# A change to a kernel

A Trainium2 kernel in raw Bass. Each change is traced through the code before it is run; then its result is given, and at the end why.

## The inputs

From the reference program:

~~~python
kernel_name = 'mk_flamingo_gated_d1_seqx_r4_2a80f2'
~~~

The reference program's inputs, by name, type and shape:

~~~text
x: float32 [4, 512, 512]
itok_BxS_13_99985: int32 [4, 512]
ctx_2048: float32 [4, 512, 512]
g_xattn: float32 [1]
g_ffn: float32 [1]
L0_ffn_gate_w: float32 [2048, 512]
L0_ffn_gate_b: float32 [2048]
L0_ffn_val_w: float32 [2048, 512]
L0_ffn_val_b: float32 [2048]
L0_ffn_out_w: float32 [512, 2048]
L0_ffn_out_b: float32 [512]
~~~

## The kernel

This version passes the check below. Parts that the changes do not touch are left out, as marked.

~~~python
import concourse.bass as bass
from concourse import mybir
from contextlib import ExitStack
def gated_block(nc, x, token_ids, ctx_w, g_xattn, g_ffn, gate_w, gate_b, val_w, val_b, out_w, out_b, out):
    f32, f16, bf16 = mybir.dt.float32, mybir.dt.float16, mybir.dt.bfloat16
    i32, u32 = mybir.dt.int32, mybir.dt.uint32
    ALU, ACT, AX = mybir.AluOpType, mybir.ActivationFunctionType, mybir.AxisListType
    P = 128
    B, S, D = x.shape
    N = B * S
    E = ctx_w.shape[0]
    H = gate_w.shape[0]
    KD = D // P
    TILES = N // P
    UNITS = TILES + E - 1
    COLS = N // P
    PER_EXPERT = 25000 // E
    HC = H // D
    G = H // P
    EPS = 1e-5
    MAGIC = 12582912.0
    H_SCALE, W_SCALE, GU_SCALE = 64.0, 256.0, 4.0
    QMAX = 127.0
    CEIL = MAGIC * P
    OFF = 2 * N
    XG, XT = 5, 4
    MEAN, RSTD, TOKEN, ROW = D, D + 1, D + 2, D + 3
    EARLY = 2
    BEFORE_EARLY = UNITS - 3
    W_SLOT = 8
    GAMMA_SLOT = (4, 8, 12)
    PAIRS = 3 * G // 2
# ... lines 33 to 35 left out
    x1_rows = nc.dram_tensor("x1_rows", (N, ROW), f32, kind="Internal").ap()
    ctx = ExitStack()
    with ctx:
        def sb(name, shape, dt):
            return ctx.enter_context(nc.sbuf_tensor(name, shape, dt))
        def sem(name):
            return ctx.enter_context(nc.semaphore(name))
        raw = sb("raw", [P, 3 * G, D], f32)
        raw_flat = raw[:, :, :].rearrange("p g d -> p (g d)")
        tern = sb("tern", [P, 3 * G, D], bf16)
        w_hi = sb("w_hi", [P, E * KD, D], f16)
        w_lo = sb("w_lo", [P, E * KD, D], f16)
# ... lines 48 to 51 left out
        hT_hi, hT_lo, guT_hi, guT_lo = (turned[:, i, :] for i in range(4))
# ... lines 53 to 64 left out
        mean_var = sb("mean_var", [P, 2], f32)
        rstd = sb("rstd", [P, 1], f32)
        bn6 = sb("bn6", [P, 2, 6], f32)
        halves = sb("halves", [P, 2], f32)
        magic = sb("magic", [P, 2], f32)
        gates = sb("gates", [P, 2], f32)
        tanh_g = sb("tanh_g", [P, 2], f32)
        y_scale = sb("y_scale", [P, 1], f32)
        abs_sum = sb("abs_sum", [P, PAIRS], f32)
        gam = sb("gam", [P, 3], f32)
        inv_gam = sb("inv_gam", [P, 3], f32)
        out_gam = sb("out_gam", [P, 1], f32)
        gam_sum = sb("gam_sum", [P, 3], f32)
        var_eps = sb("var_eps", [P, 2], f32)
        one = sb("one", [P, 1], f32)
        route = x1_sb[:, 0, :]
        ge = route[:, 0:3 * COLS].rearrange("p (k c) -> p k c", k=3)
        tokf = route[:, 48:64]
        ceiled = route[:, 64:68]
        raised = route[:, 68:72]
        base = route[:, 72:76]
        place = route[:, 80:144].rearrange("p (c e) -> p c e", e=E)
        place_m = route[:, 144:208].rearrange("p (c e) -> p c e", e=E)
        slot_f = route[:, 208:224]
        unit_a = route[:, 224:240]
        unit_f = route[:, 240:256]
        row_f = route[:, 256:272]
        absent = route[:, 272:272 + UNITS]
        padding = route[:, 76:80]
        shift = route[:, 300:300 + 3 * UNITS].rearrange("p (k u) -> p k u", k=3)
        place_of = route[:, 360:360 + UNITS]
# ... lines 96 to 104 left out
        def area(n, dt=f32):
            v = raw_flat[:, at[0]:at[0] + n]
            at[0] += n
            return v if dt == f32 else v.bitcast(dt)
# ... lines 109 to 121 left out
        row_at = area(XT)
        assert at[0] <= G * D * 2
        z = area(2 * H).rearrange("p (b d) -> p b d", b=2)
        z_frees = -(-at[0] // (2 * D))
        y_out = area(2 * D).rearrange("p (b d) -> p b d", b=2)
        assert at[0] <= 3 * G * D
        bank = [ctx.enter_context(nc.psum_tensor(f"bank{i}", [P, D], f32)) for i in range(8)]
        hT_ps, a_ps, guT_ps, y_ps = bank[0:4]
        wT_ps = [bank[4][:, :].bitcast(bf16), bank[5][:, :].bitcast(bf16)]
        small = bank[6]
        prefix_ps = small[:, 0:(COLS + 1) * E]
        perm_ps = small[:, 128:128 + UNITS]
        gam_ps = bank[7]
        ctx_order = (1, 2, 3, 4, 5, 7, 0, 1, 2, 3, 4, 5, 7, 2, 3, 4)
        ctx_bank = [bank[n] for n in ctx_order]
        g_ps, v_ps = bank[0:2], bank[2:4]
        ziT_ps = wT_ps
        xiT_ps = bank[6][:, :].bitcast(bf16)[:, 0:D]
        o_ps = bank[7]
        tok_loaded, gates_loaded = sem("tok_loaded"), sem("gates_loaded")
        ctx_loaded = [sem(f"ctx_loaded{e}") for e in range(E)]
        raw_loaded = [sem(f"raw_loaded{n}") for n in range(12)]
        consts_made, consts32, consts16 = sem("consts_made"), sem("consts32"), sem("consts16")
        mask_made, prefix_done, hot_made, perm_done = sem("mask_made"), sem("prefix_done"), sem("hot_made"), sem("perm_done")
        route_step, gather_ready, scatter_ready, experts_ready = (
            sem("route_step"), sem("gather_ready"), sem("scatter_ready"), sem("experts_ready"))
        row_loaded, named = [sem(f"row_loaded{n}") for n in range(XT)], sem("named")
        unit_hot_made, silu_first = sem("unit_hot_made"), sem("silu_first")
        ctxT_done, whi_made, wlo_made = sem("ctxT_done"), sem("whi_made"), sem("wlo_made")
        tanh_made, yscale_made = sem("tanh_made"), sem("yscale_made")
        gathered = [sem(f"gathered{n}") for n in range(XG)]
        scattered = [sem(f"scattered{n}") for n in range(2)]
        rstd_made = sem("rstd_made")
        unit_bn, unit_aggr, x1_bn, x1_stats, eps_added, x1_ready = (
            sem("unit_bn"), sem("unit_aggr"), sem("x1_bn"), sem("x1_stats"), sem("eps_added"), sem("x1_ready"))
        h_made, hT_done, hThi_made, hTlo_made = sem("h_made"), sem("hT_done"), sem("hThi_made"), sem("hTlo_made")
        a_done, silu_made, gu_made = sem("a_done"), sem("silu_made"), sem("gu_made")
        guT_done, guThi_made, guTlo_made = sem("guT_done"), sem("guThi_made"), sem("guTlo_made")
        y_done, x1_made = sem("y_done"), sem("x1_made")
        abs_summed, gam_done, gam_step, gam_made = sem("abs_summed"), sem("gam_done"), sem("gam_step"), sem("gam_made")
        rounded, signed, wT_done, wT_kept = sem("rounded"), sem("signed"), sem("wT_done"), sem("wT_kept")
        bias_loaded = sem("bias_loaded")
        x1_loaded = [sem(f"x1_loaded{n}") for n in range(XT)]
        xn_made, x_step, xs_made, xq_made, xi_made, xiT_done, xiT_kept = (
            sem("xn_made"), sem("x_step"), sem("xs_made"), sem("xq_made"), sem("xi_made"), sem("xiT_done"), sem("xiT_kept"))
        g_done, v_done, g_made, v_made, s_made, z_made = (
            sem("g_done"), sem("v_done"), sem("g_made"), sem("v_made"), sem("s_made"), sem("z_made"))
        zmax_made, z_step, zs_made, zq_made, zi_made, ziT_done, ziT_kept = (
            sem("zmax_made"), sem("z_step"), sem("zs_made"), *([sem(f"{name}{half}") for half in range(2)] for name in (
                "zq_made", "zi_made", "ziT_done", "ziT_kept")))
        xs2_made, zs2_made, outgam_made = sem("xs2_made"), sem("zs2_made"), sem("outgam_made")
        o_done, o_made, biased, stored = sem("o_done"), sem("o_made"), sem("biased"), [sem("stored0"), sem("stored1")]
        block = ctx.enter_context(nc.Block())
        def flat(ap):
            return ap.rearrange("p a b -> p (a b)")
        @block.sync
        def _(sp):
            sp.dma_start(tok[:, :], tok_v).then_inc(tok_loaded, 16)
            for e in range(E):
                sp.dma_start(raw[:, 2 * G + KD * e:2 * G + KD * (e + 1), :],
                             ctx_w[e, :, :].rearrange("(c p) d -> p c d", p=P)).then_inc(ctx_loaded[e], 16)
            sp.dma_start(gates[:, 0:1], g_xattn.partition_broadcast(P)).then_inc(gates_loaded, 16)
            sp.dma_start(gates[:, 1:2], g_ffn.partition_broadcast(P)).then_inc(gates_loaded, 16)
            for q in range(XG):
                sp.wait_ge(gathered[q], 16)
            for n in range(12):
                if n >= XG:
                    sp.wait_ge(gathered[n % XG], 16 * (n // XG + 1))
                m, q = n // 4, n % 4
                if m < 2:
                    w = (gate_w, val_w)[m]
                    rows = w[q * 4 * P:(q + 1) * 4 * P, :].rearrange("(g p) d -> p g d", p=P)
                    sp.dma_start(raw[:, m * G + 4 * q:m * G + 4 * q + 4, :], rows).then_inc(raw_loaded[n], 16)
                else:
                    if q == 0:
                        sp.wait_ge(ctxT_done, E * KD)
                    for k in range(KD):
                        cols = out_w[k * P:(k + 1) * P, q * 4 * P:(q + 1) * 4 * P].rearrange("p (g m) -> p g m", m=P)
                        sp.dma_start(raw[:, 2 * G + 4 * q:2 * G + 4 * q + 4, k * P:(k + 1) * P], cols).then_inc(raw_loaded[n], 16)
# ... lines 201 to 204 left out
            def stored_units(count):
                for n in range(2):
                    sp.wait_ge(scattered[n], 16 * ((count + 1 - n) // 2))
            def load_rows(t, n):
                sp.dma_start(x1_in[:, n, :], x1_rows[bass.ds(t * P, P), :]).then_inc(x1_loaded[n], 16)
            def load_tokens(t, n):
                sp.dma_start(row_at[:, n:n + 1], x1_rows[bass.ds(t * P, P), TOKEN:ROW],
                             allow_slow_non_contiguous=True).then_inc(row_loaded[n], 16)
            stored_units(BEFORE_EARLY)
            for t in range(EARLY):
# ... lines 215 to 230 left out
        def _(pool):
            nc.gpsimd.memset(one[:, :], 1.0).then_inc(consts32, 1)
            nc.gpsimd.memset(mask[:, COLS, :], 0.0).then_inc(consts16, 1)
            nc.gpsimd.memset(ones16[:, :], 1.0).then_inc(consts16, 1)
            nc.gpsimd.memset(before16[:, :], 1.0).then_inc(consts_made, 1)
            pool.wait_ge(consts_made, 1)
            nc.gpsimd.affine_select(out=before16[:, :], in_=before16[:, :], compare_op=ALU.is_gt, fill=0.0,
                                    base=0, pattern=[[1, P]], channel_multiplier=-1).then_inc(consts16, 1)
            nc.gpsimd.memset(ident32[:, :], 0.0).then_inc(consts_made, 1)
            pool.wait_ge(consts_made, 2)
            nc.gpsimd.affine_select(out=ident32[:, :], in_=ident32[:, :], compare_op=ALU.not_equal, fill=1.0,
                                    base=0, pattern=[[-1, P]], channel_multiplier=1).then_inc(consts_made, 1)
            for ap, pattern, first, step in ((iota_unit, [[P, UNITS]], 0, 0), (iota_id, [[1, COLS]], 1, COLS),
                                             (iota_place, [[P, UNITS]], 0, 1), (iota_col, [[1, P]], 0, 0)):
                nc.gpsimd.iota(ap, pattern=pattern, base=first, channel_multiplier=step,
                               allow_small_or_imprecise_dtypes=True).then_inc(consts32, 1)
            for ap, value in ((halves[:, 0:1], -0.5), (halves[:, 1:2], EPS),
                              (magic[:, 0:1], MAGIC), (magic[:, 1:2], -MAGIC), (ones32[:, :], 1.0)):
                nc.gpsimd.memset(ap, value).then_inc(consts32, 1)
            pool.wait_ge(consts_made, 3)
            nc.gpsimd.tensor_copy(ident16[:, :], ident32[:, :]).then_inc(consts16, 1)
            def gather(j):
                if j >= XG:
                    pool.wait_ge(x1_made, j - XG + 1)
                nc.gpsimd.indirect_dma_start(
                    out=xg[:, j % XG, :], out_offset=None, in_=x_rows,
                    in_offset=bass.IndirectOffsetOnAxis(ap=gather_at[:, j:j + 1], axis=0)).then_inc(gathered[j % XG], 16)
            def scatter(j):
                if j == 0:
                    pool.wait_ge(scatter_ready, 1)
                if j == BEFORE_EARLY:
                    for t in range(EARLY):
                        pool.wait_ge(x1_loaded[t], 16)
                        pool.wait_ge(row_loaded[t], 16)
                pool.wait_ge(named, j + 1)
                pool.wait_ge(x1_ready, j + 1)
                nc.gpsimd.indirect_dma_start(
                    out=x1_rows, out_offset=bass.IndirectOffsetOnAxis(ap=scatter_at[:, j:j + 1], axis=0),
# ... lines 269 to 271 left out
            def rstd_of(var, to, kind, stats, n, made):
                pool.wait_ge(stats, n + 1)
                if n:
                    pool.wait_ge(made, n)
                eps = var_eps[:, kind:kind + 1]
                nc.gpsimd.tensor_tensor(eps, var, halves[:, 1:2], ALU.add).then_inc(eps_added, 1)
                eps_adds[0] += 1
                pool.wait_ge(eps_added, eps_adds[0])
                nc.gpsimd.tensor_tensor(to, eps, halves[:, 0:1], ALU.pow).then_inc(made, 1)
            def unit_rstd(j):
                rstd_of(mean_var[:, 1:2], rstd[:, :], 0, unit_aggr, j, rstd_made)
            def x1_rstd(j):
                column = x1_sb[:, j % 2, RSTD:RSTD + 1]
                rstd_of(column, column, 1, x1_stats, j, x1_ready)
                nc.gpsimd.tensor_copy(x1_sb[:, j % 2, TOKEN:ROW].bitcast(u32), gather_at[:, j:j + 1]).then_inc(named, 1)
            def round_pair(p):
                m = p // (G // 2)
                if p % (G // 2) == 0:
                    pool.wait_ge(gam_made, m + 1)
                    for q in range(4):
                        pool.wait_ge(raw_loaded[4 * m + q], 16 if m < 2 else 16 * KD)
                w = flat(raw[:, 2 * p:2 * p + 2, :])
                nc.gpsimd.tensor_scalar(w, w, inv_gam[:, m:m + 1], magic[:, 0:1], ALU.mult, ALU.add).then_inc(rounded, 1)
            pool.wait_ge(consts32, 10)
            pool.wait_ge(gather_ready, 1)
            for j in range(XG):
                gather(j)
            for j in range(2):
                unit_rstd(j)
            for j in range(UNITS + 2):
                if j + 2 < UNITS:
                    unit_rstd(j + 2)
                if j >= 2:
                    x1_rstd(j - 2)
                    scatter(j - 2)
                if XG <= j + XG - 1 < UNITS:
                    gather(j + XG - 1)
                if W_SLOT <= j + 1 < W_SLOT + PAIRS // 2:
                    round_pair(2 * (j + 1 - W_SLOT))
                    round_pair(2 * (j + 1 - W_SLOT) + 1)
            def zi_free(u):
                for half in range(2):
                    pool.wait_ge(ziT_done[half], u)
            def unshift_z(u, half):
                pool.wait_ge(consts32, 10)
                pool.wait_ge(zq_made[half], u)
                a, b = half * H // 2, (half + 1) * H // 2
                nc.gpsimd.tensor_scalar(zi[:, a:b], zq[:, a:b], magic[:, 1:2], one[:, 0:1],
                                        ALU.add, ALU.mult).then_inc(zi_made[half], 1)
            def z_chunk(t, c):
                pool.wait_ge(s_made, HC * t + c + 1)
                pool.wait_ge(v_made, HC * t + c + 1)
                nc.gpsimd.tensor_tensor(flat(z[:, bass.ds(t % 2, 1), c * D:(c + 1) * D]), s_post[:, c % 2, :],
                                        v_pre[:, c % 2, :], ALU.mult).then_inc(z_made, 1)
            def add_bias(t):
                pool.wait_ge(xn_made, t + 1)
                v = flat(x1_in[:, bass.ds(t % XT, 1), 0:D])
                nc.gpsimd.tensor_tensor(v, v, bias_o, ALU.add).then_inc(biased, 1)
            def store(former, n):
                pool.wait_ge(consts32, 10)
                pool.wait_ge(o_made, former)
                nc.gpsimd.indirect_dma_start(
                    out=out_rows, out_offset=bass.IndirectOffsetOnAxis(ap=row_at[:, n:n + 1].bitcast(u32), axis=0),
                    in_=y_out[:, n % 2, :], in_offset=None).then_inc(stored[n % 2], 16)
            def slot(t, n, before=True, before2=True, after=True, unit=True, last=False):
                dynamic = not isinstance(t, int)
                t = pool.snap(t) if dynamic else t
                former = pool.snap(t - 1) if dynamic else t - 1
                if unit:
                    z_chunk(t, 0)
                if after and before:
                    add_bias(t + 1)
                if unit:
                    z_chunk(t, 1)
                if before2:
                    zi_free(former)
                if unit:
                    z_chunk(t, 2)
                if before:
                    unshift_z(t, 0)
                if unit and not last:
                    z_chunk(t, 3)
                if before and not last:
                    unshift_z(t, 1)
                if before2:
                    store(former, (n - 2) % XT)
            pool.wait_ge(signed, z_frees)
            slot(0, 0, before=False, before2=False)
            pool.wait_ge(z_step, 1)
            add_bias(0)
            add_bias(1)
# ... lines 363 to 365 left out
            with pool.Fori(1, TILES // XT - 1) as r:
                for n in range(XT):
                    slot(r * XT + n, n)
            for n in range(XT):
                slot(TILES - XT + n, n, after=(n < XT - 1), last=(n == XT - 1))
            store(TILES - 1, XT - 2)
            store(TILES, XT - 1)
        @block.tensor
        def _(pe):
            pe.wait_ge(consts16, 3)
            pe.wait_ge(mask_made, 1)
            mask_flat = flat(mask[:, :, :])
            nc.tensor.matmul(prefix_ps, before16[:, :], mask_flat, start=True, stop=False)
            for s in range(1, COLS + 1):
                last = nc.tensor.matmul(prefix_ps[:, s * E:], ones16[:, :], mask_flat[:, 0:(COLS + 1 - s) * E],
                                        start=False, stop=(s == COLS))
            last.then_inc(prefix_done, 1)
            def ctx_group(n):
                e, kd = n // KD, n % KD
                if n == 0:
                    pe.wait_ge(consts_made, 3)
                if kd == 0:
                    pe.wait_ge(ctx_loaded[e], 16)
                if ctx_order[n] in ctx_order[:n]:
                    former = max(i for i in range(n) if ctx_order[i] == ctx_order[n])
                    pe.wait_ge(wlo_made, former + 1)
                for c in range(KD):
                    last = nc.tensor.transpose(ctx_bank[n][:, c * P:(c + 1) * P],
                                               raw[:, 2 * G + KD * e + c, kd * P:(kd + 1) * P], ident32[:, :])
                last.then_inc(ctxT_done, 1)
            for n in range(4):
                ctx_group(n)
            pe.wait_ge(unit_hot_made, 1)
            for c in range(COLS):
                pe.wait_ge(hot_made, c + 1)
                last = nc.tensor.matmul(perm_ps, row_hot[:, c, :], unit_hot[:, 1, c, :],
                                        start=(c == 0), stop=(c == COLS - 1))
            last.then_inc(perm_done, 1)
            for n in range(4, E * KD - 2):
                ctx_group(n)
            def turn_h(j):
                pe.wait_ge(h_made, j + 1)
                for k in range(KD):
                    last = nc.tensor.transpose(hT_ps[:, k * P:(k + 1) * P], h_sb[:, k * P:(k + 1) * P], ident32[:, :])
                last.then_inc(hT_done, 1)
            def expert_of(j):
                return pe.value_load(expert_row[0:1, bass.ds(j, 1)], min_val=0, max_val=(E - 1) * KD)
            def product(acc, hi, lo, e4, wlo=None, between=None):
                for i, (a, w) in enumerate(((hi, w_hi), (lo, w_hi), (hi, w_lo))):
                    if i == 2 and wlo is not None:
                        pe.wait_ge(wlo_made, wlo)
                    if i == 1 and between is not None:
                        between()
                    for k in range(KD):
                        last = nc.tensor.matmul(acc[:, :], a[:, k * P:(k + 1) * P], flat(w[:, bass.ds(e4 + k, 1), :]),
                                                start=(k == 0 and i == 0), stop=(k == KD - 1 and i == 2))
                return last
            def turn_gu(j):
                pe.wait_ge(gu_made, j + 1)
                for k in range(KD):
                    last = nc.tensor.transpose(guT_ps[:, k * P:(k + 1) * P], gu_sb[:, k * P:(k + 1) * P], ident32[:, :])
                last.then_inc(guT_done, 1)
            def turn_pair(p, b, first=False):
                pe.wait_ge(signed, p + 1)
                if not first:
                    pe.wait_ge(wT_kept, p - 1)
                for i in range(2):
                    for k in range(KD):
                        c = i * D + k * P
                        last = nc.tensor.transpose(wT_ps[b][:, c:c + P], sign_sb[:, b, c:c + P], ident16[:, :])
                last.then_inc(wT_done, 1)
            def slot(j, before=True, unit=True, after=True, pairs=False, first_pairs=False, wlo=None):
                if before:
                    turn_gu(j - 1)
                if unit:
                    e4 = expert_of(j)
                    pe.wait_ge(hTlo_made, j + 1)
                    product(a_ps, hT_hi, hT_lo, e4, wlo).then_inc(a_done, 1)
                if after:
                    turn_h(j + 1)
                if pairs:
                    for b in range(2):
                        turn_pair(2 * (j - W_SLOT - 1) + b, b, first_pairs)
                if before:
                    e4 = expert_of(j - 1)
                    pe.wait_ge(guTlo_made, j)
                    if not (isinstance(j, int) and j == 1):
                        pe.wait_ge(x1_made, j - 1)
                    product(y_ps, guT_hi, guT_lo, e4).then_inc(y_done, 1)
            def sum_gamma(m):
                pe.wait_ge(abs_summed, G // 2 * (m + 1))
                pe.wait_ge(consts32, 10)
                if m:
                    pe.wait_ge(gam_made, m)
                of = slice(G // 2 * m, G // 2 * (m + 1))
                nc.tensor.matmul(gam_ps[:, of], ones32[:, :], abs_sum[:, of], start=True, stop=True).then_inc(gam_done, 1)
            pe.wait_ge(wlo_made, 7)
            turn_h(0)
            for n in range(E * KD - 2, E * KD):
                ctx_group(n)
            pe.wait_ge(whi_made, E * KD)
            pe.wait_ge(wlo_made, 8)
            pe.wait_ge(experts_ready, 1)
            slot(0, before=False, wlo=E * KD)
            for j in range(1, W_SLOT + 1):
                slot(j)
                if j in GAMMA_SLOT:
                    sum_gamma(GAMMA_SLOT.index(j))
            slot(W_SLOT + 1, pairs=True, first_pairs=True)
            with pe.Fori(W_SLOT + 2, GAMMA_SLOT[2] + 1) as j:
                slot(j, pairs=True)
            sum_gamma(2)
            with pe.Fori(GAMMA_SLOT[2] + 1, UNITS - 1) as j:
                slot(j, pairs=True)
            slot(UNITS - 1, after=False, pairs=True)
            def turn_x(t):
                pe.wait_ge(xi_made, t + 1)
                for k in range(KD):
                    last = nc.tensor.transpose(xiT_ps[:, k * P:(k + 1) * P], xi[:, k * P:(k + 1) * P], ident16[:, :])
                last.then_inc(xiT_done, 1)
            def gate_val(t, c, start=False, only=(0, 1)):
                n = HC * t + c
                for m in only:
                    ps, made, done = ((g_ps, g_made, g_done), (v_ps, v_made, v_done))[m]
                    if not (start and c < 2):
                        pe.wait_ge(made, n - 1)
                    for k in range(KD):
                        rhs = tern[:, m * G + c * KD:m * G + (c + 1) * KD, k * P:(k + 1) * P]
                        last = nc.tensor.matmul(ps[c % 2][:, :].rearrange("p (a b) -> p a b", b=P),
                                                flat(xiT[:, bass.ds(t % 2, 1), k * P:(k + 1) * P]), rhs, start=(k == 0), stop=(k == KD - 1))
                    last.then_inc(done, 1)
            def turn_z(t, half):
                pe.wait_ge(zi_made[half], t + 1)
                for k in range(G // 2):
                    c = half * H // 2 + k * P
                    last = nc.tensor.transpose(ziT_ps[half][:, k * P:(k + 1) * P], zi[:, c:c + P], ident16[:, :])
                last.then_inc(ziT_done[half], 1)
            def down(t, half, start=False):
                pe.wait_ge(ziT_kept[half], t + 1)
                if half == 0 and start:
                    pe.wait_ge(wT_kept, PAIRS)
                elif half == 0:
                    pe.wait_ge(o_made, t)
                for k in range(half * G // 2, (half + 1) * G // 2):
                    last = nc.tensor.matmul(o_ps[:, :], ziT[:, k, :], tern[:, 2 * G + k, :],
                                            start=(k == 0), stop=(k == G - 1))
                if half == 1:
                    last.then_inc(o_done, 1)
            def ffn_slot(t, unit=True, before=True, after=True, start=False, start_down=False):
                if unit:
                    pe.wait_ge(xiT_kept, t + 1)
# ... lines 517 to 537 left out
            pe.wait_ge(x1_made, UNITS - 1)
            product(y_ps, guT_hi, guT_lo, e4, between=lambda: turn_x(0)).then_inc(y_done, 1)
            pe.wait_ge(xiT_kept, 1)
            pe.wait_ge(wT_kept, G)
# ... lines 542 to 554 left out
            gate_val(1, 3)
            ffn_slot(2, start_down=True)
            with pe.Fori(3, TILES - 1) as t:
                ffn_slot(t)
            ffn_slot(TILES - 1, after=False)
            for t in (TILES - 2, TILES - 1):
                if t == TILES - 2:
                    turn_z(t, 0)
                    down(t, 0)
                    turn_z(t, 1)
                else:
                    turn_z(t, 0)
                    turn_z(t, 1)
                    down(t, 0)
                down(t, 1)
        @block.scalar
        def _(act):
            act.wait_ge(consts32, 1)
            nc.scalar.activation(tanh_g[:, 0:1], one[:, :], ACT.Silu).then_inc(silu_first, 1)
            def w_high(n):
                act.wait_ge(ctxT_done, n + 1)
                nc.scalar.activation(w_hi[:, n, :], ctx_bank[n][:, :], ACT.Copy, scale=W_SCALE).then_inc(whi_made, 1)
            for n in range(E * KD - 2):
                w_high(n)
            def h_hi(j):
                act.wait_ge(hT_done, j + 1)
                nc.scalar.activation(hT_hi, hT_ps[:, :], ACT.Copy, scale=H_SCALE).then_inc(hThi_made, 1)
            def silu(j):
                act.wait_ge(a_done, j + 1)
                nc.scalar.activation(gu_sb[:, :], a_ps[:, :], ACT.Silu, scale=1 / (H_SCALE * W_SCALE)).then_inc(silu_made, 1)
            def gu_hi(j):
                act.wait_ge(guT_done, j + 1)
                nc.scalar.activation(guT_hi, guT_ps[:, :], ACT.Copy, scale=GU_SCALE).then_inc(guThi_made, 1)
            def sum_abs(p):
                act.wait_ge(raw_loaded[p // 2], 16 if p < G else 16 * KD)
                if p:
                    act.wait_ge(abs_summed, p)
                nc.scalar.activation(flat(tern[:, 2 * p:2 * p + 2, :]), flat(raw[:, 2 * p:2 * p + 2, :]), ACT.Abs,
                                     accum_out=abs_sum[:, p:p + 1]).then_inc(abs_summed, 1)
            def sign_pair(p, b, first=False):
                act.wait_ge(rounded, p + 1)
                if not first:
                    act.wait_ge(wT_done, p - 1)
                nc.scalar.activation(sign_sb[:, b, :], flat(raw[:, bass.ds(2 * p, 2), :]), ACT.Sign,
                                     bias=magic[:, 1:2]).then_inc(signed, 1)
            h_hi(0)
            for n in range(E * KD - 2, E * KD):
                w_high(n)
            act.wait_ge(gates_loaded, 32)
            act.wait_ge(silu_first, 1)
            nc.scalar.activation(tanh_g[:, :], gates[:, :], ACT.Tanh).then_inc(tanh_made, 1)
            def slot(j, before=True, unit=True, after=True, sums=False, pairs=False, first_pairs=False):
                if before:
                    gu_hi(j - 1)
                if sums:
                    sum_abs(2 * j)
                    sum_abs(2 * j + 1)
                if unit:
                    silu(j)
                if after:
                    h_hi(j + 1)
                if pairs:
                    for b in range(2):
                        sign_pair(2 * (j - W_SLOT) + b, b, first_pairs)
# ... lines 619 to 623 left out
            def x_round(t):
                act.wait_ge(xs_made, t + 1)
                nc.scalar.activation(xq, xn, ACT.Identity, scale=flat(sc[:, bass.ds(t, 1), 2:3]),
                                     bias=magic[:, 0:1]).then_inc(xq_made, 1)
            def x_unshift(t, start=False):
                act.wait_ge(xq_made, t + 1)
                if not start:
                    act.wait_ge(xiT_done, t)
                nc.scalar.activation(xi, xq, ACT.Identity, bias=magic[:, 1:2]).then_inc(xi_made, 1)
            def x_keep(t):
                act.wait_ge(xiT_done, t + 1)
                nc.scalar.activation(flat(xiT[:, bass.ds(t % 2, 1), :]), xiT_ps, ACT.Copy).then_inc(xiT_kept, 1)
            def z_round(t, half, start=False):
                act.wait_ge(zs_made, t + 1)
                if not start:
                    act.wait_ge(zi_made[half], t)
                a, b = half * H // 2, (half + 1) * H // 2
                nc.scalar.activation(zq[:, a:b], flat(z[:, bass.ds(t % 2, 1), a:b]), ACT.Identity,
                                     scale=flat(sc[:, bass.ds(t, 1), 12:13]), bias=magic[:, 0:1]).then_inc(zq_made[half], 1)
            def silu_gate(t, c, start=False):
                n = HC * t + c
                act.wait_ge(g_made, n + 1)
                if not (start and c < 2):
                    act.wait_ge(z_made, n - 1)
                nc.scalar.activation(s_post[:, c % 2, :], g_pre[:, c % 2, :], ACT.Silu).then_inc(s_made, 1)
            def z_keep(t, half):
                act.wait_ge(ziT_done[half], t + 1)
                nc.scalar.activation(flat(ziT[:, half * G // 2:(half + 1) * G // 2, :]), ziT_ps[half], ACT.Copy).then_inc(ziT_kept[half], 1)
            def ffn_slot(t, unit=True, before=True, before2=True, after=True, start=False, start_z=False):
                if start_z:
                    x_round(2)
# ... lines 655 to 694 left out
        def _(dve):
            steps = [0]
            def then(ins):
                steps[0] += 1
                ins.then_inc(route_step, 1)
                dve.wait_ge(route_step, steps[0])
# ... lines 701 to 724 left out
            for c in range(COLS):
                v.tensor_scalar(row_hot[:, c, :], iota_col, row_f[:, c:c + 1], None, ALU.is_equal).then_inc(hot_made, 1)
                if c == 0:
                    then(v.tensor_tensor(unit_hot[:, 0, :, :], iota_unit.unsqueeze(1).broadcast_to([P, COLS, UNITS]),
# ... lines 729 to 734 left out
            for k in range(2, E):
                then(v.scalar_tensor_tensor(exp_f[:, k - 1, :], iota_unit, base[:, k:k + 1],
                                            exp_f[:, k - 2, :], ALU.is_ge, ALU.add))
            v.tensor_scalar(expert_row[:, :], exp_f[0:1, E - 2, :], float(KD), None, ALU.mult).then_inc(experts_ready, 1)
            def w_low(n):
                dve.wait_ge(whi_made, n + 1)
                v.scalar_tensor_tensor(w_lo[:, n, :], ctx_bank[n][:, :], W_SCALE, w_hi[:, n, :],
                                       ALU.mult, ALU.subtract).then_inc(wlo_made, 1)
            def unit_rows(j):
                return flat(xg[:, bass.ds(j % XG, 1), :])
            def norm(j):
                dve.wait_ge(rstd_made, j + 1)
                v.tensor_scalar(h_sb[:, :], unit_rows(j), mean_var[:, 0:1], rstd[:, 0:1],
                                ALU.subtract, ALU.mult).then_inc(h_made, 1)
            def unit_stats(j):
                dve.wait_ge(gathered[j % XG], j // XG * 16 + 16)
                v.bn_stats(bn6[:, 0, :], unit_rows(j)).then_inc(unit_bn, 1)
                dve.wait_ge(unit_bn, j + 1)
                if j:
                    dve.wait_ge(h_made, j)
                v.bn_aggr(mean_var[:, :], bn6[:, 0, :]).then_inc(unit_aggr, 1)
            def h_low(j):
                dve.wait_ge(hThi_made, j + 1)
                v.scalar_tensor_tensor(hT_lo, hT_ps[:, :], H_SCALE, hT_hi, ALU.mult, ALU.subtract).then_inc(hTlo_made, 1)
            def gu(j):
                dve.wait_ge(silu_made, j + 1)
                v.scalar_tensor_tensor(gu_sb[:, :], a_ps[:, :], 1 / (H_SCALE * W_SCALE), gu_sb[:, :],
                                       ALU.mult, ALU.mult).then_inc(gu_made, 1)
            def gu_low(j):
                dve.wait_ge(guThi_made, j + 1)
                v.scalar_tensor_tensor(guT_lo, guT_ps[:, :], GU_SCALE, guT_hi, ALU.mult, ALU.subtract).then_inc(guTlo_made, 1)
            def x1(j):
                dve.wait_ge(y_done, j + 1)
                if j == 0:
                    dve.wait_ge(scatter_ready, 1)
                if j >= 2:
                    dve.wait_ge(scattered[j % 2], 16 * (j // 2))
                v.scalar_tensor_tensor(x1_sb[:, j % 2, 0:D], y_ps[:, :], y_scale[:, 0:1], xg[:, j % XG, :],
                                       ALU.mult, ALU.add).then_inc(x1_made, 1)
            def x1_bn_stats(j):
                dve.wait_ge(x1_made, j + 1)
                v.bn_stats(bn6[:, 1, :], x1_sb[:, j % 2, 0:D]).then_inc(x1_bn, 1)
            def x1_aggr(j):
                dve.wait_ge(x1_bn, j + 1)
                v.bn_aggr(x1_sb[:, j % 2, MEAN:MEAN + 2], bn6[:, 1, :]).then_inc(x1_stats, 1)
            def keep_pair(p, b):
                dve.wait_ge(wT_done, p + 1)
                v.tensor_copy(flat(tern[:, 2 * p:2 * p + 2, :]), wT_ps[b]).then_inc(wT_kept, 1)
            def gamma(m):
                dve.wait_ge(gam_done, m + 1)
                v.tensor_reduce(gam_sum[:, m:m + 1], gam_ps[:, G // 2 * m:G // 2 * (m + 1)], AX.X, ALU.add).then_inc(gam_step, 1)
                dve.wait_ge(gam_step, 2 * m + 1)
                v.tensor_scalar(gam[:, m:m + 1], gam_sum[:, m:m + 1], 1 / (H * D), 1e-5, ALU.mult, ALU.max).then_inc(gam_step, 1)
                dve.wait_ge(gam_step, 2 * m + 2)
                v.reciprocal(inv_gam[:, m:m + 1], gam[:, m:m + 1]).then_inc(gam_made, 1)
            def padding_before():
                then(v.tensor_tensor(padding, ceiled, prefix_ps[:, COLS * E:(COLS + 1) * E], ALU.subtract))
                for k in range(1, E):
                    v.tensor_scalar(shift[:, k - 1, :], iota_unit, base[:, k:k + 1], padding[:, k - 1:k], ALU.is_ge, ALU.mult)
                then(v.tensor_scalar(absent, perm_ps, 0.5, float(OFF), ALU.is_lt, ALU.mult))
                then(v.tensor_tensor(place_of, iota_place, absent, ALU.add))
            def scatter_places():
                for k in range(1, E - 1):
                    then(v.tensor_tensor(place_of, place_of, shift[:, k - 1, :], ALU.subtract))
                v.tensor_tensor(scatter_at[:, :], place_of, shift[:, E - 2, :], ALU.subtract).then_inc(scatter_ready, 1)
            for n in range(6):
                w_low(n)
            unit_stats(0)
            w_low(6)
            norm(0)
            for n in range(7, 11):
                w_low(n)
            h_low(0)
            for n in range(11, E * KD):
                w_low(n)
            unit_stats(1)
            norm(1)
            dve.wait_ge(tanh_made, 1)
            v.tensor_scalar(y_scale[:, :], tanh_g[:, 0:1], 1 / (GU_SCALE * W_SCALE), None, ALU.mult).then_inc(yscale_made, 1)
            dve.wait_ge(yscale_made, 1)
            for j in range(UNITS):
                if j >= 1:
                    gu_low(j - 1)
                if j >= 2:
                    x1_aggr(j - 2)
                if j == 0:
                    unit_stats(2)
                    padding_before()
                gu(j)
# ... lines 824 to 827 left out
                if 2 < j + 2 < UNITS:
                    unit_stats(j + 2)
                if 0 <= j - W_SLOT - 1 < PAIRS // 2:
                    for b in range(2):
                        keep_pair(2 * (j - W_SLOT - 1) + b, b)
# ... lines 833 to 841 left out
            def col(t, k, w=1):
                return flat(sc[:, bass.ds(t, 1), k:k + w])
            def tile_rows(t):
                return flat(x1_in[:, bass.ds(t % XT, 1), 0:D])
            def tile_norm(t, start=False):
                if not start:
                    dve.wait_ge(xq_made, t)
                of = bass.ds(t % XT, 1)
                v.tensor_scalar(xn, tile_rows(t), flat(x1_in[:, of, MEAN:MEAN + 1]), flat(x1_in[:, of, RSTD:RSTD + 1]),
                                ALU.subtract, ALU.mult).then_inc(xn_made, 1)
            def x_max(t):
                dve.wait_ge(xn_made, t + 1)
                v.tensor_reduce(col(t, 0), xn, AX.X, ALU.max, apply_absolute_value=True).then_inc(x_step, 1)
            def x_gamma(t):
                dve.wait_ge(x_step, 2 * t + 1)
                v.tensor_scalar(col(t, 1), col(t, 0), 1e-5, 1 / QMAX, ALU.max, ALU.mult).then_inc(x_step, 1)
            def x_scales(t):
                dve.wait_ge(x_step, 2 * t + 2)
                v.reciprocal(col(t, 2), col(t, 1)).then_inc(xs_made, 1)
                v.tensor_scalar(col(t, 3, 2), gam[:, 0:2], col(t, 1), None, ALU.mult).then_inc(xs2_made, 1)
            def pre_gate(t, c, start=False):
                n = HC * t + c
                if c == 0:
                    dve.wait_ge(xs2_made, t + 1)
                dve.wait_ge(g_done, n + 1)
                if not (start and c < 2):
                    dve.wait_ge(s_made, n - 1)
                v.scalar_tensor_tensor(g_pre[:, c % 2, :], g_ps[c % 2][:, :], col(t, 3), bias_g[:, c * D:(c + 1) * D],
                                       ALU.mult, ALU.add).then_inc(g_made, 1)
            def pre_val(t, c, start=False):
                n = HC * t + c
                dve.wait_ge(v_done, n + 1)
                if not (start and c < 2):
                    dve.wait_ge(z_made, n - 1)
                v.scalar_tensor_tensor(v_pre[:, c % 2, :], v_ps[c % 2][:, :], col(t, 4), bias_v[:, c * D:(c + 1) * D],
                                       ALU.mult, ALU.add).then_inc(v_made, 1)
            def z_max(t, c):
                dve.wait_ge(z_made, HC * t + c + 1)
                v.tensor_reduce(col(t, 5 + c), flat(z[:, bass.ds(t % 2, 1), c * D:(c + 1) * D]), AX.X, ALU.max,
                                apply_absolute_value=True).then_inc(zmax_made, 1)
            def z_max_all(t):
                dve.wait_ge(zmax_made, HC * t + HC)
                v.tensor_reduce(col(t, 9), col(t, 5, 4), AX.X, ALU.max).then_inc(z_step, 1)
            def z_gamma(t):
                dve.wait_ge(z_step, 2 * t + 2)
                v.tensor_scalar(col(t, 11), col(t, 9), 1e-5, 1 / QMAX, ALU.max, ALU.mult).then_inc(z_step, 1)
            def z_scales(t):
                dve.wait_ge(z_step, 2 * t + 3)
                v.reciprocal(col(t, 12), col(t, 11)).then_inc(zs_made, 1)
                v.tensor_tensor(col(t, 13), col(t, 11), out_gam[:, 0:1], ALU.mult).then_inc(zs2_made, 1)
            def finish(t, n, tokens):
                dve.wait_ge(o_done, t + 1)
                dve.wait_ge(biased, t + 1)
                dve.wait_ge(zs2_made, t + 1)
                dve.wait_ge(row_loaded[n], tokens)
                v.scalar_tensor_tensor(flat(y_out[:, bass.ds(t % 2, 1), :]), o_ps[:, :], col(t, 13), tile_rows(t),
                                       ALU.mult, ALU.add).then_inc(o_made, 1)
# ... lines 899 to 911 left out
            dve.wait_ge(bias_loaded, 48)
            v.tensor_scalar(bias_o, bias_o, tanh_g[:, 1:2], None, ALU.mult).then_inc(z_step, 1)
            v.tensor_tensor(out_gam[:, :], gam[:, 2:3], tanh_g[:, 1:2], ALU.mult).then_inc(outgam_made, 1)
            x1_aggr(UNITS - 2)
# ... lines 916 to 920 left out
            def unshift_z(u, half):
                dve.wait_ge(zq_made[half], u)
                dve.wait_ge(ziT_done[half], u - 1)
                a, b = half * H // 2, (half + 1) * H // 2
                v.tensor_scalar(zi[:, a:b], zq[:, a:b], -MAGIC, None, ALU.add).then_inc(zi_made[half], 1)
            def ffn_slot(r, n, before=True, after=True, start=False, last=False):
                t = r * XT + n
                pre_gate(t, 0, start)
# ... lines 929 to 1001 left out
_INS = ["x", "itok_BxS_13_99985", "ctx_2048", "g_xattn", "g_ffn", "L0_ffn_gate_w", "L0_ffn_gate_b",
        "L0_ffn_val_w", "L0_ffn_val_b", "L0_ffn_out_w", "L0_ffn_out_b"]
def kernel(**inputs):
# ... lines 1005 to 1009 left out
    for name in _INS:
        a = np.ascontiguousarray(inputs[name])
        arrays[f"in_{name}"] = a
        args.append(nc.dram_tensor(f"in_{name}", a.shape, mybir.dt.from_np(a.dtype), kind="ExternalInput").ap())
    out = nc.dram_tensor("out_0", inputs["x"].shape, mybir.dt.float32, kind="ExternalOutput").ap()
# ... lines 1015 to 1017 left out
~~~

## The check

Each version is built for the chip and then run in the instruction-level simulator with its race detector on. The run must end, and the outputs must be finite and agree with the reference within bounds. A version can fail by a data race, a semaphore race, a deadlock, NaN or inf, wrong values, a read of memory that it has not written, or a refusal by the build. The simulator fills memory that was never written with NaN and refuses most reads of bytes that still belong to an earlier tile. The race detector takes semaphore waits and drains, with what follows from them, as order. Queue order serves between TensorE's matmuls and transposes, except in the row-tile case below; on another engine it does not order a compute instruction's write after an earlier compute instruction's read, whatever the distance. It also counts as data races, when nothing orders them, two engines on one PSUM bank and 32-partition quadrant, reads included; two matmuls from different row tiles of one tiling mode into one bank and quadrant; and two Pool instructions in which different Q7 cores both read or both write the same 16 partitions, the cores being counted from each operand's start partition. A wait on an engine's compute instruction covers its earlier compute instructions. Most reads of SBUF or PSUM bytes last written under another tensor's name are refused, padding included.

## Change 1, to the kernel above

~~~diff
--- before.py
+++ after.py
@@ -77,6 +77,8 @@
         gam_sum = sb("gam_sum", [P, 3], f32)
         var_eps = sb("var_eps", [P, 2], f32)
         one = sb("one", [P, 1], f32)
+        def flat_pair(buffer, p):
+            return buffer[:, 2 * p:2 * p + 2, :].rearrange("p a b -> p (a b)").bitcast(f32)
         route = x1_sb[:, 0, :]
         ge = route[:, 0:3 * COLS].rearrange("p (k c) -> p k c", k=3)
         tokf = route[:, 48:64]
@@ -134,6 +136,8 @@
         gam_ps = bank[7]
         ctx_order = (1, 2, 3, 4, 5, 7, 0, 1, 2, 3, 4, 5, 7, 2, 3, 4)
         ctx_bank = [bank[n] for n in ctx_order]
+        pool_groups = (9, 11, 13, 15)
+        w_full = {n: flat_pair(tern, PAIRS - len(pool_groups) + i) for i, n in enumerate(pool_groups)}
         g_ps, v_ps = bank[0:2], bank[2:4]
         ziT_ps = wT_ps
         xiT_ps = bank[6][:, :].bitcast(bf16)[:, 0:D]
@@ -146,6 +150,7 @@
         route_step, gather_ready, scatter_ready, experts_ready = (
             sem("route_step"), sem("gather_ready"), sem("scatter_ready"), sem("experts_ready"))
         row_loaded, named = [sem(f"row_loaded{n}") for n in range(XT)], sem("named")
+        w_full_made, wlo_pool = sem("w_full_made"), sem("wlo_pool")
         unit_hot_made, silu_first = sem("unit_hot_made"), sem("silu_first")
         ctxT_done, whi_made, wlo_made = sem("ctxT_done"), sem("whi_made"), sem("wlo_made")
         tanh_made, yscale_made = sem("tanh_made"), sem("yscale_made")
@@ -171,6 +176,11 @@
                 "zq_made", "zi_made", "ziT_done", "ziT_kept")))
         xs2_made, zs2_made, outgam_made = sem("xs2_made"), sem("zs2_made"), sem("outgam_made")
         o_done, o_made, biased, stored = sem("o_done"), sem("o_made"), sem("biased"), [sem("stored0"), sem("stored1")]
+        def group_read(engine, n):
+            if n in pool_groups:
+                engine.wait_ge(w_full_made, pool_groups.index(n) + 1)
+            else:
+                engine.wait_ge(wlo_made, n + 1 - sum(g < n for g in pool_groups))
         block = ctx.enter_context(nc.Block())
         def flat(ap):
             return ap.rearrange("p a b -> p (a b)")
@@ -296,8 +306,12 @@
             pool.wait_ge(gather_ready, 1)
             for j in range(XG):
                 gather(j)
-            for j in range(2):
-                unit_rstd(j)
+            unit_rstd(0)
+            for i, n in enumerate(pool_groups):
+                pool.wait_ge(w_full_made, i + 1)
+                pool.wait_ge(whi_made, n + 1)
+                nc.gpsimd.tensor_tensor(w_lo[:, n, :], w_full[n], w_hi[:, n, :], ALU.subtract).then_inc(wlo_pool, 1)
+            unit_rstd(1)
             for j in range(UNITS + 2):
                 if j + 2 < UNITS:
                     unit_rstd(j + 2)
@@ -388,7 +402,7 @@
                     pe.wait_ge(ctx_loaded[e], 16)
                 if ctx_order[n] in ctx_order[:n]:
                     former = max(i for i in range(n) if ctx_order[i] == ctx_order[n])
-                    pe.wait_ge(wlo_made, former + 1)
+                    group_read(pe, former)
                 for c in range(KD):
                     last = nc.tensor.transpose(ctx_bank[n][:, c * P:(c + 1) * P],
                                                raw[:, 2 * G + KD * e + c, kd * P:(kd + 1) * P], ident32[:, :])
@@ -410,10 +424,11 @@
                 last.then_inc(hT_done, 1)
             def expert_of(j):
                 return pe.value_load(expert_row[0:1, bass.ds(j, 1)], min_val=0, max_val=(E - 1) * KD)
-            def product(acc, hi, lo, e4, wlo=None, between=None):
+            def product(acc, hi, lo, e4, low_parts=False, between=None):
                 for i, (a, w) in enumerate(((hi, w_hi), (lo, w_hi), (hi, w_lo))):
-                    if i == 2 and wlo is not None:
-                        pe.wait_ge(wlo_made, wlo)
+                    if i == 2 and low_parts:
+                        pe.wait_ge(wlo_made, E * KD - len(pool_groups))
+                        pe.wait_ge(wlo_pool, len(pool_groups))
                     if i == 1 and between is not None:
                         between()
                     for k in range(KD):
@@ -434,13 +449,13 @@
                         c = i * D + k * P
                         last = nc.tensor.transpose(wT_ps[b][:, c:c + P], sign_sb[:, b, c:c + P], ident16[:, :])
                 last.then_inc(wT_done, 1)
-            def slot(j, before=True, unit=True, after=True, pairs=False, first_pairs=False, wlo=None):
+            def slot(j, before=True, unit=True, after=True, pairs=False, first_pairs=False, low_parts=False):
                 if before:
                     turn_gu(j - 1)
                 if unit:
                     e4 = expert_of(j)
                     pe.wait_ge(hTlo_made, j + 1)
-                    product(a_ps, hT_hi, hT_lo, e4, wlo).then_inc(a_done, 1)
+                    product(a_ps, hT_hi, hT_lo, e4, low_parts).then_inc(a_done, 1)
                 if after:
                     turn_h(j + 1)
                 if pairs:
@@ -459,14 +474,14 @@
                     pe.wait_ge(gam_made, m)
                 of = slice(G // 2 * m, G // 2 * (m + 1))
                 nc.tensor.matmul(gam_ps[:, of], ones32[:, :], abs_sum[:, of], start=True, stop=True).then_inc(gam_done, 1)
-            pe.wait_ge(wlo_made, 7)
+            group_read(pe, 6)
             turn_h(0)
             for n in range(E * KD - 2, E * KD):
                 ctx_group(n)
             pe.wait_ge(whi_made, E * KD)
-            pe.wait_ge(wlo_made, 8)
+            group_read(pe, 7)
             pe.wait_ge(experts_ready, 1)
-            slot(0, before=False, wlo=E * KD)
+            slot(0, before=False, low_parts=True)
             for j in range(1, W_SLOT + 1):
                 slot(j)
                 if j in GAMMA_SLOT:
@@ -574,6 +589,8 @@
             def w_high(n):
                 act.wait_ge(ctxT_done, n + 1)
                 nc.scalar.activation(w_hi[:, n, :], ctx_bank[n][:, :], ACT.Copy, scale=W_SCALE).then_inc(whi_made, 1)
+                if n in pool_groups:
+                    nc.scalar.activation(w_full[n], ctx_bank[n][:, :], ACT.Copy, scale=W_SCALE).then_inc(w_full_made, 1)
             for n in range(E * KD - 2):
                 w_high(n)
             def h_hi(j):
@@ -589,6 +606,8 @@
                 act.wait_ge(raw_loaded[p // 2], 16 if p < G else 16 * KD)
                 if p:
                     act.wait_ge(abs_summed, p)
+                if p == PAIRS - len(pool_groups):
+                    act.wait_ge(wlo_pool, len(pool_groups))
                 nc.scalar.activation(flat(tern[:, 2 * p:2 * p + 2, :]), flat(raw[:, 2 * p:2 * p + 2, :]), ACT.Abs,
                                      accum_out=abs_sum[:, p:p + 1]).then_inc(abs_summed, 1)
             def sign_pair(p, b, first=False):
@@ -802,10 +821,10 @@
             unit_stats(0)
             w_low(6)
             norm(0)
-            for n in range(7, 11):
+            for n in (7, 8, 10):
                 w_low(n)
             h_low(0)
-            for n in range(11, E * KD):
+            for n in (12, 14):
                 w_low(n)
             unit_stats(1)
             norm(1)
~~~

### Trace

1. The diff, hunk by hunk.
 - `flat_pair`: a view of two rows of a buffer, bitcast to f32.
 - `pool_groups = (9, 11, 13, 15)` and `w_full`: f32 views in `tern`, pairs 20 to 23.
 - New semaphores `w_full_made` and `wlo_pool`.
 - `group_read`: waits on `w_full_made`, or on `wlo_made` with a lower count.
 - Pool: four subtracts into `w_lo` between `unit_rstd(0)` and `unit_rstd(1)`.
 - PE: `ctx_group` uses `group_read(pe, former)`.
 - PE: `product` waits on `wlo_made` 12 and `wlo_pool` 4 under `low_parts`. `slot` passes the flag on.
 - PE: the waits for groups 6 and 7 go through `group_read`.
 - ACT: a second activation per pool group writes `w_full[n]`.
 - ACT: `sum_abs` waits for `wlo_pool` 4 at p = 20.
 - DVE: `w_low` now runs for 7, 8, 10, then 12, 14.

2. Shapes. D = 512, and the tenth `w_low` and `ctx_order` of 16 entries fit E = 4, KD = 4, with H = 2048, G = 16, PAIRS = 24. `tern` is [P, 48, 512] bf16. Pair 20 is rows 40 and 41, which is 1024 bf16 = 2048 bytes = 512 f32. Its element offset 20480 and row length 24576 are both even, so the widened view is whole words. Pairs 20 to 23 end at row 48 exactly. No tensor is added, so SBUF does not grow.

3. Operand legality. ACT reads PSUM and writes f32 to SBUF. The Pool subtract reads f32 `w_full[n]` and f16 `w_hi[:, n, :]`, both in SBUF, and writes f16 `w_lo[:, n, :]`. The Trainium skill's PSUM page says GpSimd cannot touch PSUM, and none of the three operands is there. Every operand starts at partition 0, so core k keeps its own 16 partitions.

4. Values. `w_low` computed `bank * 256 - w_hi`. Now ACT stores bank * 256 in f32, exact for a power of two, and Pool subtracts the same `w_hi`. The results agree up to the f16 rounding that both forms make.

5. Which increments feed `wlo_made`? DVE order is 0..5, 6, 7, 8, 10, 12, 14, which totals 12 = 16 - 4. `group_read(n)` gives n + 1 minus the pool groups below n. For 8 this is 9, the ninth increment. For 10 it is 11 - 1 = 10, the tenth. For 6 it is 7 and for 7 it is 8. All counts match a single in-order producer. `w_full_made` has only ACT, and `wlo_pool` only Pool.

6. Bank reuse in `ctx_group`. Banks by n: 0→1, 1→2, 2→3, 3→4, 4→5, 5→7, 6→0, 7→1, 8→2, 9→3, 10→4, 11→5, 12→7, 13→2, 14→3, 15→4.
 - n = 7 waits for group 0, count 1; n = 12 waits for group 5, count 6.
 - n = 13 waits for group 8, count 9, which also implies `whi_made` 9.
 - n = 14 waits for former 9, a pool group: `w_full_made` 1. That ACT instruction is the second read of bank 3, and the wait covers `w_high(9)`'s first read as well.
 - n = 15 waits for former 10: `wlo_made` 10.

7. Does the second ACT read meet a DVE read of the same bank? For n = 9, 11, 13, 15 DVE has no `w_low`. ACT reads banks 3, 5, 2, 4. DVE may then be reading group 8 (bank 2), 10 (bank 4), 12 (bank 7) or 14 (bank 3). Group 13's ACT read of bank 2 follows the transpose that waited for group 8. Group 15's read of bank 4 follows the transpose that waited for group 10. During ACT's read of group 9, bank 3's DVE reader of group 2 is finished, since transpose 9 waited for it. No pair is left open.

8. Later users of those banks. `turn_h(0)` writes bank 0 after group 6. `a_ps`, bank 1, waits for count 8. Bank 2 as `guT_ps` is first written in `turn_gu(0)`, after `slot(0)`, whose product waited for `wlo_pool` 4. Pool had waited for `w_full_made` 4 before its fourth increment, so every ACT read is behind it. `y_ps` (bank 3), `wT_ps` (4, 5) and `gam_ps` (7) come later still, behind the same wait and `wlo_made` 12.

9. Product operands. `w_lo` rows 9, 11, 13, 15 are written by Pool. The first reader is i = 2 in slot 0, behind both waits. Later slots follow on PE, which has already waited. `w_hi` is behind `whi_made` 16.

10. Deadlock? `unit_rstd(0)` comes before the Pool subtracts, so `norm(0)` can run. Then `turn_h(0)` runs, then `ctx_group(14)` (needs ACT group 9, issued in the range up to 13) and `ctx_group(15)` (needs `w_low(10)`, before `h_low(0)`). ACT does `h_hi(0)` after group 13, then 14 and 15. Group 13's transpose needs `w_low(8)`, behind `norm(0)` only. Pool's n = 15 needs `w_high(15)`, which depends on none of `unit_rstd(1)`, `norm(1)` or a later gather. DVE's `norm(1)` waits for `rstd_made` 2, which Pool reaches after its fourth subtract. PE slot 0 needs `hTlo_made` 1, issued before that. No cycle appears.

11. Ordering lost with `w_low(15)`. Does `norm(1)` overwrite `h_sb` while `turn_h(0)` reads it? `h_low(0)` earlier waited for `hThi_made` 1, which followed `hT_done` 1, so this is ordered. `unit_stats(1)` writes `mean_var` after `h_made` 1, itself after `rstd_made` 1. `unit_rstd(1)` rewrites `rstd` after `unit_aggr` 2, which comes after `norm(0)`. These orders survive the move.

12. Who touches `tern` pairs 20 to 23? ACT writes w_full, and Pool reads it behind `w_full_made` i + 1. `sum_abs(20)` overwrites pair 20 after `wlo_pool` 4. Pairs 21 to 23 are written by later ACT instructions behind that same wait. p indexes a Python list (`raw_loaded[p // 2]`), so `p == 20` is tested statically and reached. `sum_abs(2 * j)` reaches 20 in slot 10, long after Pool finishes. `keep_pair` comes after rounding, itself after `gam_made` and the sums. Pairs 0 to 19 do not overlap.

13. Could scratch constants share those rows? The declarations of `row_hot`, `unit_hot` and the iotas are left out, so this cannot be settled directly. `row_hot` and `unit_hot` are read by PE before group 4, and `w_full[9]` needs `ctxT_done` 10, so those reads would be finished. Constants read later are not shown to lie there.

14. Weighing. The riskiest new access is the reuse of `tern` pairs 20 to 23 by `sum_abs`, closed by `act.wait_ge(wlo_pool, len(pool_groups))`. Next is bank 3 under group 14, closed by `w_full_made` 1. No printed line leaves a fault, so the forecast is a pass, with the unseen scratch placement as the remaining doubt.

Verdict before the run: it passes the check (chance of passing: 87 in 100).

### Result

The version passed the check.

## Why change 1 passed

A near version deadlocked:

~~~text
DeadlockException: Deadlock detected!
simulate(): machine quiescent with 9 timeline(s) still parked — deadlock:
  Core 0: PL waits for ACT, ACT waits for PL.
  The program has branches, so an instruction said to be still to come may never run.
  Core 0: PL is stuck at I-254 (EventSemaphore, just before kernel.py:313): w_full_made (Sem134) is 3 and must be >= 4. ACT I-3562 (Activation, kernel.py:593) would add 1, but comes 4 instructions after I-3556, where ACT is stuck.
[cut]
~~~

From that version to this one:

~~~diff
--- before.py
+++ after.py
@@ -138,5 +138,5 @@
         ctx_bank = [bank[n] for n in ctx_order]
         pool_groups = (9, 11, 13, 15)
-        w_full = {n: flat_pair(tern, i) for i, n in enumerate(pool_groups)}
+        w_full = {n: flat_pair(tern, PAIRS - len(pool_groups) + i) for i, n in enumerate(pool_groups)}
         g_ps, v_ps = bank[0:2], bank[2:4]
         ziT_ps = wT_ps
@@ -603,9 +603,10 @@
                 act.wait_ge(guT_done, j + 1)
                 nc.scalar.activation(guT_hi, guT_ps[:, :], ACT.Copy, scale=GU_SCALE).then_inc(guThi_made, 1)
-            act.wait_ge(wlo_pool, len(pool_groups))
             def sum_abs(p):
                 act.wait_ge(raw_loaded[p // 2], 16 if p < G else 16 * KD)
                 if p:
                     act.wait_ge(abs_summed, p)
+                if p == PAIRS - len(pool_groups):
+                    act.wait_ge(wlo_pool, len(pool_groups))
                 nc.scalar.activation(flat(tern[:, 2 * p:2 * p + 2, :]), flat(raw[:, 2 * p:2 * p + 2, :]), ACT.Abs,
                                      accum_out=abs_sum[:, p:p + 1]).then_inc(abs_summed, 1)
~~~

The easiest break is where ACT waits for `wlo_pool` 4. Pool's fourth subtract needs `w_full_made` 4, and ACT itself makes that increment in `w_high(15)`. ACT's first loop, `range(E * KD - 2)`, covers groups 0 to 13 and so gives `w_full_made` only 3, from groups 9, 11 and 13. Groups 14 and 15 follow `h_hi(0)`.

The near version put `act.wait_ge(wlo_pool, len(pool_groups))` between the definitions of `gu_hi` and `sum_abs`, at block level. It was therefore issued before `h_hi(0)` and `w_high(15)`. The message shows that cycle: PL is stuck with `w_full_made` at 3 of 4, and ACT I-3562, which would add 1, comes after I-3556, where ACT is stuck.

In this version the wait stands inside `sum_abs`, under `if p == PAIRS - len(pool_groups)`, so it is issued only with pair 20, after ACT's fourth full copy. The move from pairs 0 to 3 to pairs 20 to 23 makes that late wait sufficient: `sum_abs(0)` to `sum_abs(19)` touch none of the borrowed rows, and in-order issue puts pairs 21 to 23 behind the wait. The rule, that an engine must not wait on what depends on its own later instruction, comes from the code and the message.

On a chip. No chip run of this version is shown, and a pass in the simulator leaves that open.

The trace in hindsight. The forecast was right. Step 12 decided it: it places the `wlo_pool` wait at pair 20, "long after Pool finishes", and so closes the reuse of the rows. Step 10 found no cycle but never followed ACT's own wait on `wlo_pool`, the edge on which the near version deadlocked; step 1 lists that wait, and steps 12 and 14 take it up only as a matter of overwriting. Step 12's slot 10 rests on calls partly left out, though the printed `sum_abs(2 * j)` gives pair 20 at j = 10. Step 13 left open whether other data share those rows of `tern`; the run reports no race, refused read or wrong value from such sharing.

To carry over. When a buffer is lent to a two-engine handoff, find where the wait that guards its reuse is actually issued, including statements between nested definitions, and check that it follows every increment by the same engine that the other engine needs first.
